# A change to a kernel

A Trainium2 kernel in raw Bass. Each change is traced through the code before it is run; then its result is given, and at the end why.

## The inputs

From the reference program:

~~~python
kernel_name = 'mk_seq_postln_d1_jaxref_r8_995574'
_drawn_inputs = setup_inputs
def setup_inputs(seed: int=0):
    np.random.seed(seed)
    _w = jnp.asarray
    def _L0_attn_setup():
        import jax, jax.numpy as jnp
        import numpy as np
        B, S, DM = (2, 256, 256)
        H, KVH, HD = (16, 4, 128)
        REP = H // KVH
        ROPE_BASE = 10000.0
        EPS = 1e-06
        def _rope_tables(seq_len, dim):
            inv_freq = 1.0 / ROPE_BASE ** (jnp.arange(0, dim, 2, dtype=jnp.float32) / dim)
            t = jnp.arange(seq_len, dtype=jnp.float32)
            freqs = jnp.outer(t, inv_freq)
            emb = jnp.concatenate([freqs, freqs], -1)
            return (jnp.cos(emb), jnp.sin(emb))
        def _rotate_half(x):
            d = x.shape[-1] // 2
            return jnp.concatenate([-x[..., d:], x[..., :d]], axis=-1)
        key = jax.random.key(seed)
        k0, k1, k2, k3, k4 = jax.random.split(key, 5)
        w = lambda k, o, i: jax.random.normal(k, (o, i), jnp.float32) * (1.0 / np.sqrt(i))
        return {'x': jax.random.normal(k0, (B, S, DM), jnp.float32), 'Wq': w(k1, H * HD, DM), 'Wk': w(k2, KVH * HD, DM), 'Wv': w(k3, KVH * HD, DM), 'Wo': w(k4, DM, H * HD)}
    _L0_attn_in = _L0_attn_setup()
    def _L0_ffn_setup():
        import jax, jax.numpy as jnp
        import numpy as np
        D_MODEL = 256
        HIDDEN = int(2 * D_MODEL * 4 / 3)
        def ternary_quant(w):
            s = jnp.mean(jnp.abs(w))
            q = jnp.clip(jnp.round(w / s), -1.0, 1.0) * s
            return w + jax.lax.stop_gradient(q - w)
        key = jax.random.key(seed)
        k0, k1, k2, k3 = jax.random.split(key, 4)
        x = jax.random.normal(k0, (4, 512, D_MODEL), dtype=jnp.float32)
        std_in = 1.0 / np.sqrt(D_MODEL)
        std_h = 1.0 / np.sqrt(HIDDEN)
        w1 = jax.random.uniform(k1, (HIDDEN, D_MODEL), jnp.float32, -std_in, std_in)
        w3 = jax.random.uniform(k2, (HIDDEN, D_MODEL), jnp.float32, -std_in, std_in)
        w2 = jax.random.uniform(k3, (D_MODEL, HIDDEN), jnp.float32, -std_h, std_h)
        return {'x': x, 'w1': w1, 'w3': w3, 'w2': w2}
    _L0_ffn_in = _L0_ffn_setup()
    _d = {'L0_attn_x': _L0_attn_in['x'], 'L0_attn_Wq': _L0_attn_in['Wq'], 'L0_attn_Wk': _L0_attn_in['Wk'], 'L0_attn_Wv': _L0_attn_in['Wv'], 'L0_attn_Wo': _L0_attn_in['Wo'], 'L0_ffn_w1': _L0_ffn_in['w1'], 'L0_ffn_w3': _L0_ffn_in['w3'], 'L0_ffn_w2': _L0_ffn_in['w2']}
    _x0 = _d['L0_attn_x']
    _d['L0_attn_x'] = jax.random.normal(jax.random.fold_in(jax.random.key(seed), 1), (1, 1024, 256), dtype=_x0.dtype)
    del _x0
    return _d
def setup_inputs(seed=0):
    import zlib
    import numpy as np
    out = dict(_drawn_inputs(seed))
    spreads = {}
    factors = {}
    for name, (base, spread) in spreads.items():
        noise = np.random.default_rng([zlib.crc32(name.encode()), seed]).standard_normal(out[name].shape)
        drawn = base * np.exp(spread * noise) if base else spread * noise
        out[name] = jnp.asarray(drawn.astype(out[name].dtype))
    for name, factor in factors.items():
        out[name] = (out[name] * factor).astype(out[name].dtype)
    return out
~~~

## The kernel

This version passes the check below. Parts that the changes do not touch are left out, as marked.

~~~python
from contextlib import ExitStack
import numpy as np
import concourse.bass as bass
from concourse import mybir
P = 128
F32 = mybir.dt.float32
F32R = mybir.dt.float32r
ALU = mybir.AluOpType
ACT = mybir.ActivationFunctionType
S, DM = 1024, 256
HEADS, KV_HEADS, HD = 16, 4, 128
REP = HEADS // KV_HEADS
HIDDEN = int(2 * DM * 4 / 3)
ROPE_BASE = 10000.0
DEN_EPS = 1e-6
LN_EPS = 1e-5
CHUNKS = S // P
KT = DM // P
GROUPS = KV_HEADS
GW = REP * HD
VW = HD + 1
VS = HD + 2
HALF = HD // 2
HALVES = 2
HALF_S = S // HALVES
TILES = HALF_S // P
HC = -(-HIDDEN // P)
HW = HIDDEN // HC + 1
HID = [min(HW, HIDDEN - j * HW) for j in range(HC)]
ROPE_W = HALF + HD
PIECE = KT * GW
LOOP = 4
FFN_LOOP = 12
class Stage:
    def __init__(self, sem, per, whole):
# ... lines 36 to 41 stand in the diff
            return ctx.enter_context(nc.sbuf_tensor(name, shape, dt))
        def sem(name):
            return ctx.enter_context(nc.semaphore(name))
        def stage(name, per=1, whole=LOOP):
            return Stage(sem(name), per, whole)
# ... lines 47 to 50 left out
        x_all = sb("x_all", [P, CHUNKS, DM])
        xt_all = sb("xt_all", [P, KT, S])
        raw = sb("raw", [P, 3 * PIECE])
        w_hi = sb("w_hi", [P, KT * 6 * GW], F32R)
# ... lines 55 to 57 left out
        N1, N2 = KT * HIDDEN, HC * DM
        raw_ffn = sb("raw_ffn", [P, 2 * N1 + N2])
        raw1 = raw_ffn[:, 0:N1]
        raw3 = raw_ffn[:, N1:2 * N1]
        raw2 = raw_ffn[:, 2 * N1:]
        waste = raw[:, 0:N2]
# ... lines 64 to 94 left out
        neg_half = sb("neg_half", [P, TILES])
        x1t_hi = sb("x1t_hi", [P, KT, S], F32R)
        x1t_lo = sb("x1t_lo", [P, KT, S], F32R)
        mv2 = sb("mv2", [P, TILES, 2])
        stats2 = sb("stats2", [P, TILES, 6])
        veps2 = sb("veps2", [P, TILES])
        rstd2 = sb("rstd2", [P, TILES])
        shift2 = sb("shift2", [P, TILES])
        ones = sb("ones", [P, P])
        wsum = sb("wsum", [P, 4])
        scale = sb("scale", [P, 12])
# ... lines 106 to 111 stand in the diff
        w_lo_u = w_lo[:, :].rearrange("p (u k n) -> p u k n", u=6, k=KT)
        tanh_h = [rc[0], rc[1]]
        gate_a = rs[0]
        gate = [rs[1], k_rot]
        ps = ctx.enter_context(nc.psum_tensor("ps", [P, 8, 512], F32))
        proj_ps = [ps[:, 0, :], ps[:, 1, :]]
        turn_ps = ps[:, 2, :]
        score_ps = ps[:, 3, :]
        o_ps = ps[:, 4:6, 0:2 * VS].rearrange("p b (h w) -> p b h w", w=VS)
# ... lines 121 to 128 stand in the diff
        s_xt = sem("other_xt_loaded")
        s_x = sem("x_loaded")
        s_w = [sem(f"weight_slot_loaded{i}") for i in range(len(slots))]
# ... lines 132 to 140 left out
        p_q = stage("q_projected", GROUPS)
# ... lines 142 to 150 left out
        a_q = stage("q_exp_relu", GROUPS)
# ... lines 152 to 156 left out
        a_x1 = stage("x1_high_split")
        a_abs = sem("w1_w2_summed")
        v_x = stage("x_low_split")
        v_kr = stage("k_multiplied")
        v_qr = stage("q_multiplied", GROUPS)
# ... lines 162 to 164 left out
        v_pr = stage("probs_ready", GROUPS)
# ... lines 166 to 169 left out
        v_al = stage("attn_low_split", GROUPS)
        v_y = stage("residual_added")
        v_bs = stage("stats_ready")
        v_mv = stage("mean_ready")
        v_ve = stage("variance_ready")
        v_x1 = stage("x1_ready")
# ... lines 176 to 182 stand in the diff
        g_ql = stage("q_low_split", GROUPS)
        g_rs = stage("rstd_ready")
        g_x1 = stage("x1_kept")
        f_h = stage("h1_h3_ready", HC, FFN_LOOP)
        f_y = stage("y2_added", HC, FFN_LOOP)
        f_th = stage("tanh_ready", HC, FFN_LOOP)
        f_gh = stage("gate_high_split", HC, FFN_LOOP)
        f_a = stage("gate_silu_ready", HC, FFN_LOOP)
        f_g = stage("gate_ready", HC, FFN_LOOP)
        f_gl = stage("gate_low_split", HC, FFN_LOOP)
# ... lines 193 to 201 stand in the diff
        H0, H1 = 0, FFN_LOOP
        def start_at_one_round(eng, *stages):
            for st in stages:
# ... lines 205 to 212 stand in the diff
        IN_SLOT = [["k", 0], ["v", 1], [2], [3]]
        ROTATED_IN_SLOT = [["k", 0], [1], [2], [3]]
# ... lines 215 to 217 left out
        for u in UNITS:
            src = wd[u] if u in wd else wq_t[:, u * GW:(u + 1) * GW]
# ... lines 220 to 236 left out
                eng.wait_ge(v_wlo, BY_DVE.index(i) + 1)
        def bank(u):
# ... lines 239 to 244 stand in the diff
        block = ctx.enter_context(nc.Block())
        @block.sync
        def _(sp):
            xt_src = x_t.rearrange("(k p) s -> p k s", p=P)
            early = 2 * P + ROPE_W
            def wait_used(i):
                wait_low_split(sp, i)
                if i < NU:
                    st = {"k": p_k, "v": p_v}.get(UNITS[i], p_q)
                    sp.wait_ge(st.sem, st.done(0, 0 if st is not p_q else UNITS[i]))
# ... lines 255 to 267 left out
            sp.dma_start(x_all[:, :, :], x_seq.rearrange("(c p) d -> p c d", p=P)).then_inc(s_x, 16)
# ... lines 269 to 271 left out
            sp.dma_start(raw1.rearrange(kn, k=KT), w1_t.rearrange("(k p) n -> p k n", p=P)).then_inc(s_w1, 16)
            sp.dma_start(raw3.rearrange(kn, k=KT), w3_t.rearrange("(k p) n -> p k n", p=P)).then_inc(s_w3, 16)
            full = (HC - 1) * HW
            sp.dma_start(raw2[0:HW, 0:(HC - 1) * DM].rearrange("p (j n) -> p j n", n=DM),
                         w2_t[0:full, :].rearrange("(j p) n -> p j n", p=HW)).then_inc(s_w2, 16)
            sp.dma_start(raw2[0:HID[-1], (HC - 1) * DM:], w2_t[full:HIDDEN, :]).then_inc(s_w2, 16)
            for half in (H0, H1):
                for s in range(TILES):
                    sp.wait_ge(f_o.sem, f_o.done(half, s))
                    row = half // FFN_LOOP * TILES + s
                    sp.dma_start(out[row * P:(row + 1) * P, :], x_all[:, row, :]).then_inc(s_out, 16)
            sp.wait_ge(s_out, 16 * CHUNKS)
        @block.tensor
        def _(pe):
            start_at_one_round(pe, p_k, p_v, p_q, p_qt, p_kt, p_sc, p_o, p_at, p_y, p_x1t, f_h, f_y)
            def project(c, u):
                if u == "k":
                    pe.wait_ge(a_x.sem, a_x.done(c))
                    pe.wait_ge(v_x.sem, v_x.done(c))
                    pe.wait_ge(v_qr.sem, v_qr.done(c - LOOP, 2))
                elif u == 0:
                    pe.wait_ge(v_qr.sem, v_qr.done(c, -1))
                elif u == "v":
                    pe.wait_ge(v_kr.sem, v_kr.done(c))
                elif u == 1:
                    pe.wait_ge(v_qr.sem, v_qr.done(c, 0))
                elif u == 2:
                    pe.wait_ge(a_v.sem, a_v.done(c))
                else:
                    pe.wait_ge(v_qr.sem, v_qr.done(c, 1))
# ... lines 302 to 308 left out
            def project_first(i):
# ... lines 310 to 313 left out
                elif u == 1:
                    pe.wait_ge(v_qr.sem, v_qr.done(0, 0))
                elif u == 2:
                    pe.wait_ge(a_v.sem, a_v.done(0))
                elif u == 3:
                    pe.wait_ge(v_qr.sem, v_qr.done(0, 1))
# ... lines 320 to 323 left out
            def turn_q(c, g, first=False):
# ... lines 325 to 329 left out
                else:
                    pe.wait_ge(a_q.sem, a_q.done(c, g - 1))
# ... lines 332 to 335 left out
            def turn_k(c, par, first=False):
                pe.wait_ge(v_kf.sem, v_kf.done(c))
                pe.wait_ge(a_q.sem, a_q.done(c, 0 if first else -1))
                for g in range(GROUPS):
                    last = nc.tensor.transpose(turn_ps[:, g * P:(g + 1) * P],
                                               kf[par][:, g * HD:(g + 1) * HD], ident)
                ends(last, p_kt)
            def scores(c, g, par):
# ... lines 344 to 347 left out
                pe.wait_ge(v_pr.sem, v_pr.done(c, g - 1))
                parts = [(kt_lo, q_hi), (kt_hi, q_hi), (kt_hi, q_lo)]
                for n, (kp, qp) in enumerate(parts):
                    last = nc.tensor.matmul(score_ps, kp[par][:, g * P:(g + 1) * P], qp[:, :],
                                            start=(n == 0), stop=(n == 2))
                ends(last, p_sc)
            def attend(c, g, par, no_state=False, last_chunk=False):
                pe.wait_ge(v_pr.sem, v_pr.done(c, g))
# ... lines 356 to 359 left out
                for h in range(REP):
                    o = o_ps[:, h // 2, h % 2, 0:VW]
                    last = nc.tensor.matmul(o, probs[:, h * P:(h + 1) * P], v1[par][:, g, 0:VW],
                                            start=True, stop=no_state)
                    if not no_state:
                        last = nc.tensor.matmul(o, qf[g % 2][:, h * P:(h + 1) * P], state[:, g, 0:VW],
                                                start=False, stop=True)
                if not last_chunk:
                    last = nc.tensor.matmul(upd_ps, kf[par][:, g * HD:(g + 1) * HD],
                                            v1[par][:, g, 0:VW], start=True, stop=True)
                ends(last, p_o)
# ... lines 371 to 377 stand in the diff
                                               attn[:, h * HD:(h + 1) * HD], ident)
                ends(last, p_at)
            def out_project(c, g):
                pe.wait_ge(v_al.sem, v_al.done(c, g))
                if g == 0:
                    pe.wait_ge(v_y.sem, v_y.done(c, -1))
                for h in range(REP):
                    hh = g * REP + h
                    parts = [(at_lo, wo_hi), (at_hi, wo_hi), (at_hi, wo_lo)]
                    for n, (ap, wp) in enumerate(parts):
                        last = nc.tensor.matmul(y_ps, ap[:, h * P:(h + 1) * P], wp[:, hh, :],
                                                start=(hh == 0 and n == 0),
                                                stop=(hh == HEADS - 1 and n == 2))
                if g == GROUPS - 1:
                    ends(last, p_y)
# ... lines 393 to 403 stand in the diff
                at = half // FFN_LOOP * HALF_S
                n = HID[j]
                for T, dst in zip((T1, T3), h_ps[pair]):
                    for k in range(KT):
                        for m, xp in enumerate([x1t_lo, x1t_hi]):
                            last = nc.tensor.matmul(dst[0:n, :], T[:, k, j * HW:j * HW + n],
                                                    xp[:, k, at:at + HALF_S],
# ... lines 411 to 423 stand in the diff
                if not first:
                    turn_attn(*before(c, g))
# ... lines 426 to 453 left out
            pe.wait_ge(a_abs, 3)
            pe.wait_ge(v_abs, 1)
            pe.wait_ge(v_pr.sem, v_pr.done(0, 3))
            nc.tensor.matmul(score_ps[:, 0:4], ones[:, :], wsum[:, :], start=True, stop=True).then_inc(p_sum, 1)
            pe.wait_ge(v_scale, 2)
# ... lines 459 to 463 left out
            for g in range(GROUPS):
                if g < GROUPS - 1:
# ... lines 466 to 492 stand in the diff
            turn_x1(C7)
            down(H0, HC - 2)
            down(H0, HC - 1)
# ... lines 496 to 506 stand in the diff
                    pe.wait_ge(f_r.sem, f_r.done(H0, TILES - 1))
                if j >= 2:
                    down(H1, j - 2)
            down(H1, HC - 2)
            down(H1, HC - 1)
        @block.scalar
        def _(act):
            start_at_one_round(act, a_x, a_q, a_qh, a_k, a_kt, a_v, a_at, a_x1, f_th, f_gh, f_o)
            def copy(out_ap, in_ap):
                return nc.scalar.activation(out_ap, in_ap, ACT.Copy)
            def split_x(c):
                if c is not LOOP:
                    act.wait_ge(p_q.sem, p_q.done(c, -1))
                ends(copy(xc_hi[:, :, :], xt_all[:, :, rows_of(c)]), a_x)
            def split_weight(i):
                act.wait_ge(s_w[i % len(slots)], 16 * (i // len(slots) + 1))
                copy(split_piece(i)[0], raw_piece(i)).then_inc(s_whi, 1)
# ... lines 524 to 540 left out
            def copy_v(c, par):
                act.wait_ge(p_v.sem, p_v.done(c))
                act.wait_ge(p_o.sem, p_o.done(c - 2 * LOOP, GROUPS - 1))
                ends(copy(v1[par][:, :, 0:HD], bank("v").rearrange("p (g d) -> p g d", g=GROUPS)), a_v)
            def split_kt(c, par):
                act.wait_ge(p_kt.sem, p_kt.done(c))
                ends(copy(kt_hi[par][:, :], turn_ps), a_kt)
            def split_attn(c, g):
                act.wait_ge(p_at.sem, p_at.done(c, g))
# ... lines 550 to 557 stand in the diff
                    split_x(c + LOOP)
                q_parts(*nxt)
# ... lines 560 to 571 left out
            def sum_w1():
# ... lines 573 to 576 left out
                nc.scalar.activation(waste[:, 0:N1], raw1, ACT.Abs, accum_out=wsum[:, 0:1]).then_inc(a_abs, 1)
            def sum_w2():
                full, p, q = (HC - 1) * DM, HID[0], HID[-1]
                act.wait_ge(s_w2, 32)
                act.wait_ge(a_abs, 1)
                nc.scalar.activation(waste[0:p, 0:full], raw2[0:p, 0:full], ACT.Abs,
                                     accum_out=wsum[0:p, 2:3]).then_inc(a_abs, 1)
# ... lines 584 to 608 stand in the diff
            k_parts(0)
            copy_v(0, 0)
# ... lines 611 to 632 left out
            for g in range(GROUPS):
# ... lines 634 to 638 left out
                if g == 1:
                    act.wait_ge(g_q.sem, g_q.done(C7, 3))
# ... lines 641 to 668 stand in the diff
                               v_al, v_y, v_bs, v_mv, v_ve, v_x1, v_xl, f_a, f_g, f_gl, f_r, f_bs,
                               f_mv, f_ve, f_nb)
            def split_x(c):
                dve.wait_ge(a_x.sem, a_x.done(c))
                ends(nc.vector.tensor_tensor(xc_lo[:, :, :], xt_all[:, :, rows_of(c)],
                                             xc_hi[:, :, :].bitcast(F32), ALU.subtract), v_x)
            def split_weight(i):
                hi, lo = split_piece(i)
                dve.wait_ge(s_whi, i + 1)
                nc.vector.tensor_tensor(lo, raw_piece(i), hi.bitcast(F32), ALU.subtract).then_inc(v_wlo, 1)
            def rotate(c, u):
# ... lines 680 to 683 left out
                else:
                    dve.wait_ge(p_q.sem, p_q.done(c, u))
# ... lines 686 to 691 left out
                src = bank(u).rearrange("p (a e) -> p a e", e=HALF)
# ... lines 693 to 696 left out
                last = nc.vector.tensor_tensor(rs[b][:, :].rearrange(halves, t=2, e=HALF),
# ... lines 698 to 709 left out
            def make_qf(c, g):
                dve.wait_ge(a_q.sem, a_q.done(c, g))
# ... lines 712 to 722 left out
            def normalise(c, g, last_chunk=False):
                dve.wait_ge(p_o.sem, p_o.done(c, g))
                ends(nc.vector.tensor_scalar(den[:, :].rearrange("p (b h) -> p b h", b=2),
                                             o_ps[:, :, :, HD], DEN_EPS, None, ALU.add), v_de)
                if not last_chunk:
                    ends(nc.vector.tensor_tensor(state[:, g, 0:VW], upd_ps, state[:, g, 0:VW],
                                                 ALU.add), v_st)
                dve.wait_ge(v_de.sem, v_de.done(c, g))
                ends(nc.vector.reciprocal(rden[:, :], den[:, :]), v_rden)
                dve.wait_ge(v_rden.sem, v_rden.done(c, g))
                dve.wait_ge(p_at.sem, p_at.done(c, g - 1))
                rb = rden[:, :].rearrange("p (b h) -> p b h", b=2).unsqueeze(3).to_broadcast([P, 2, 2, HD])
                ends(nc.vector.tensor_tensor(attn[:, :].rearrange("p (b h d) -> p b h d", b=2, h=2),
                                             o_ps[:, :, :, 0:HD], rb, ALU.mult), v_at)
            def split_attn(c, g):
# ... lines 738 to 748 stand in the diff
                ends(nc.vector.bn_aggr(mv[:, :], stats[:, :]), v_mv)
                dve.wait_ge(v_mv.sem, v_mv.done(c))
                ends(nc.vector.tensor_scalar(veps[:, :], mv[:, 1:2], LN_EPS, None, ALU.add), v_ve)
            def make_x1(c):
                dve.wait_ge(g_rs.sem, g_rs.done(c))
                dve.wait_ge(p_x1t.sem, p_x1t.done(c, -1))
                dve.wait_ge(g_x1.sem, g_x1.done(c, -1))
                ends(nc.vector.tensor_scalar(x1c[:, :], res[:, :], mv[:, 0:1], rstd[:, :],
# ... lines 757 to 764 stand in the diff
                dve.wait_ge(s_set, 2)
                nc.vector.tensor_reduce(wsum[:, 1:2], raw3, mybir.AxisListType.X, ALU.add,
                                        apply_absolute_value=True).then_inc(v_abs, 1)
            def slot(c, g, par, first=False, x1=True, weights=(), sum_weights=False):
# ... lines 769 to 783 left out
                    rotate(c + LOOP, u)
                if g == 2:
# ... lines 786 to 808 stand in the diff
                if j:
                    dve.wait_ge(f_g.sem, f_g.done(half, j - 1))
                ends(nc.vector.scalar_tensor_tensor(gate_a[0:n, :], tanh_h[j % 2][0:n, :], 1.0,
                                                    h_ps[pair][0][0:n, :], ALU.add, ALU.mult), f_a)
# ... lines 813 to 839 stand in the diff
            nc.vector.memset(ones[:, :], 1.0)
            nc.vector.memset(neg_half[:, :], -0.5).then_inc(s_set, 1)
# ... lines 842 to 868 left out
            nc.vector.tensor_scalar(scale[:, 0:3], score_ps[:, 0:3], inv, None, ALU.mult).then_inc(v_scale, 1)
            dve.wait_ge(v_scale, 1)
            nc.vector.scalar_tensor_tensor(scale[:, 2:3], score_ps[:, 3:4], inv, scale[:, 2:3],
                                           ALU.mult, ALU.add).then_inc(v_scale, 1)
            dve.wait_ge(v_scale, 2)
            nc.vector.tensor_scalar(scale[:, 3:6], scale[:, 0:3], 0.5, None, ALU.mult)
            nc.vector.tensor_scalar(scale[:, 8:11], scale[:, 0:3], -0.5, None, ALU.mult)
            nc.vector.tensor_scalar(scale[:, 6:7], scale[:, 0:1], 0.5, None, ALU.mult)
            nc.vector.tensor_scalar(scale[:, 7:8], scale[:, 0:1], scale[:, 1:2], 0.5, ALU.mult,
                                    ALU.mult).then_inc(v_scale, 1)
            with dve.Fori(LOOP, C7 - 2 * LOOP + 1, 2 * LOOP) as c:
                for g in range(GROUPS):
# ... lines 881 to 944 stand in the diff
            def split_weight(i):
                hi, lo = split_piece(i)
                pool.wait_ge(s_whi, i + 1)
                nc.gpsimd.tensor_tensor(lo, raw_piece(i), hi.bitcast(F32), ALU.subtract).then_inc(g_wlo, 1)
            def add_rotation(c, u):
                b = PRODUCTS[u]
                if u == "k":
                    pool.wait_ge(v_kr.sem, v_kr.done(c))
                    pool.wait_ge(a_k.sem, a_k.done(c, -1))
                    dst, st = k_rot, g_k
                else:
                    pool.wait_ge(v_qr.sem, v_qr.done(c, u))
                    pool.wait_ge(p_qt.sem, p_qt.done(c - LOOP, u))
                    dst, st = q_rot[u], g_q
                ends(nc.gpsimd.tensor_tensor(dst[:, :], rc[b][:, :], rs[b][:, :], ALU.add), st)
            def q_low(c, g):
                pool.wait_ge(a_qh.sem, a_qh.done(c, g))
                ends(nc.gpsimd.tensor_tensor(q_lo[:, :], qf[g % 2][:, :], q_hi[:, :].bitcast(F32),
                                             ALU.subtract), g_ql)
            def power(c):
                pool.wait_ge(v_ve.sem, v_ve.done(c))
                ends(nc.gpsimd.tensor_tensor(rstd[:, :], veps[:, :], neg_half[:, 0:1], ALU.pow), g_rs)
            def keep_x1(c):
# ... lines 968 to 973 stand in the diff
                    add_rotation(c + LOOP, u)
                if g == 0 and not first:
# ... lines 976 to 987 left out
            slot(0, 1, x1=False)
            split_weight(8)
# ... lines 990 to 1012 stand in the diff
    angle = np.outer(np.arange(S, dtype=np.float32), inv_freq).astype(np.float32)
    cos, sin = np.cos(angle), np.sin(angle)
# ... lines 1015 to 1037 left out
~~~

## The check

Each version is built for the chip and then run in the instruction-level simulator with its race detector on. The run must end, and the outputs must be finite and agree with the reference within bounds. A version can fail by a data race, a semaphore race, a deadlock, NaN or inf, wrong values, a read of memory that it has not written, or a refusal by the build. The simulator fills memory that was never written with NaN and refuses most reads of bytes that still belong to an earlier tile.

## Change 1, to the kernel above

~~~diff
--- before.py
+++ after.py
@@ -36,6 +36,8 @@
         self.sem, self.step, self.whole = sem, whole // per, whole
     def done(self, base, k=0):
         return base + self.whole + (k + 1) * self.step
+    def part_done(self, base, k, part):
+        return base + self.whole + k * self.step + (part + 1) * (self.step // 2)
 def build(nc, x_seq, x_t, wq_t, wk_t, wv_t, wo_t, w1_t, w3_t, w2_t, tables, out):
     with ExitStack() as ctx:
         def sb(name, shape, dt=F32):
@@ -106,6 +108,8 @@
         T1 = w_hi[:, 0:N1].rearrange("p (k n) -> p k n", k=KT)
         T3 = w_hi[:, N1:2 * N1].rearrange("p (k n) -> p k n", k=KT)
         T2 = w_hi[:, 2 * N1:2 * N1 + N2].rearrange("p (j n) -> p j n", j=HC)
+        below1, below2 = waste[:, 0:N1], waste[:, 0:N2]
+        below3 = w_hi[:, 2 * N1 + N2:3 * N1 + N2]
         g_hi = w_lo[:, 0:HC * HALF_S].rearrange("p (j n) -> p j n", j=HC)
         g_lo = w_lo[:, HC * HALF_S:2 * HC * HALF_S].rearrange("p (j n) -> p j n", j=HC)
         w_hi_u = w_hi[:, :].rearrange("p (u k n) -> p u k n", u=6, k=KT)
@@ -121,8 +125,9 @@
         upd_ps = ps[:, 4, 2 * VS:2 * VS + VW]
         at_ps = ps[:, 6, :]
         y_ps = ps[:, 7, 0:DM]
-        h_ps = [(ps[:, 0, :], ps[:, 1, :]), (ps[:, 6, :], ps[:, 7, :])]
-        y2_ps = [ps[:, b, 0:DM] for b in (4, 5, 2, 3)]
+        h_ps = [(ps[:, 0, :], ps[:, 1, :]), (ps[:, 2, :], ps[:, 3, :])]
+        y2_ps = [ps[:, b, 0:DM] for b in (4, 5, 6, 7)]
+        last_x1t_ps = ps[:, 0, 0:DM]
         s_const = sem("first_tables_loaded")
         s_rope = sem("other_tables_loaded")
         s_xt0 = sem("first_xt_loaded")
@@ -176,7 +181,7 @@
         v_xl = stage("x1_low_split")
         v_abs = sem("w3_summed")
         v_scale = sem("weight_scales_ready")
-        v_neg = sem("below_ready")
+        g_neg = sem("below_ready")
         v_t = sem("ternary_ready")
         g_k = stage("k_rotated")
         g_q = stage("q_rotated", GROUPS)
@@ -193,9 +198,9 @@
         f_r = stage("y2_residual_added", TILES, FFN_LOOP)
         f_bs = stage("y2_stats_ready", TILES, FFN_LOOP)
         f_mv = stage("y2_mean_ready", TILES, FFN_LOOP)
-        f_ve = stage("y2_variance_ready", 1, FFN_LOOP)
-        f_rs = stage("y2_rstd_ready", 1, FFN_LOOP)
-        f_nb = stage("y2_shift_ready", 1, FFN_LOOP)
+        f_ve = stage("y2_variance_ready", 2, FFN_LOOP)
+        f_rs = stage("y2_rstd_ready", 2, FFN_LOOP)
+        f_nb = stage("y2_shift_ready", 2, FFN_LOOP)
         f_o = stage("out_ready", TILES, FFN_LOOP)
         s_out = sem("out_stored")
         C6, C7 = (CHUNKS - 2) * LOOP, (CHUNKS - 1) * LOOP
@@ -205,8 +210,8 @@
                 eng.sem_inc(st.sem, st.whole)
         def skip_first_chunk(eng, *stages):
             start_at_one_round(eng, *stages)
-        def ends(inst, st):
-            inst.then_inc(st.sem, st.step)
+        def ends(inst, st, parts=1):
+            inst.then_inc(st.sem, st.step // parts)
         def before(c, g):
             return (c, g - 1) if g else (c - LOOP, GROUPS - 1)
         UNITS = ["k", 0, "v", 1, 2, 3]
@@ -239,6 +244,7 @@
             return proj_ps[UNITS.index(u) % 2]
         def rows_of(c):
             return bass.ds(c * (P // LOOP), P)
+        PARTS = [slice(0, HALF_S // 2), slice(HALF_S // 2, HALF_S)]
         def r2(half, s):
             b = [kf[0], kf[1], probs, attn][half // FFN_LOOP * 2 + s // 2]
             return b[:, (s % 2) * DM:(s % 2 + 1) * DM]
@@ -371,7 +377,7 @@
             def turn_attn(c, g):
                 pe.wait_ge(v_at.sem, v_at.done(c, g))
                 pe.wait_ge(v_al.sem, v_al.done(c, g - 1))
-                if g == 1:
+                if g == (2 if c is C7 else 1):
                     pe.wait_ge(v_xl.sem, v_xl.done(c - LOOP))
                 for h in range(REP):
                     last = nc.tensor.transpose(at_ps[:, h * P:(h + 1) * P],
@@ -393,11 +399,12 @@
             def turn_x1(c):
                 pe.wait_ge(v_x1.sem, v_x1.done(c))
                 if c is C7:
-                    pe.wait_ge(v_al.sem, v_al.done(c, GROUPS - 1))
+                    pe.wait_ge(f_g.sem, f_g.done(H0, HC - 2))
                 else:
-                    pe.wait_ge(v_al.sem, v_al.done(c + LOOP, 0))
+                    pe.wait_ge(v_al.sem, v_al.done(c + LOOP, 1 if c is C6 else 0))
+                dst = last_x1t_ps if c is C7 else at_ps
                 for k in range(KT):
-                    last = nc.tensor.transpose(at_ps[:, k * P:(k + 1) * P],
+                    last = nc.tensor.transpose(dst[:, k * P:(k + 1) * P],
                                                x1c[:, k * P:(k + 1) * P], ident)
                 ends(last, p_x1t)
             def hidden(half, j, pair):
@@ -411,13 +418,20 @@
                                                     start=(k == 0 and m == 0), stop=(k == KT - 1 and m == 1))
                 ends(last, f_h)
             def down(half, j):
-                pe.wait_ge(f_gl.sem, f_gl.done(half, j))
+                in_parts = (half, j) == (H1, HC - 1)
+                if not in_parts:
+                    pe.wait_ge(f_gl.sem, f_gl.done(half, j))
                 n = HID[j]
                 for s in range(TILES):
-                    for m, gp in enumerate([g_lo, g_hi]):
+                    if in_parts and s % 2 == 0:
+                        pe.wait_ge(f_gl.sem, f_gl.part_done(half, j, s // 2))
+                    for m, gp in enumerate([g_hi, g_lo]):
                         last = nc.tensor.matmul(y2_ps[s], gp[0:n, j, s * P:(s + 1) * P], T2[0:n, j, :],
                                                 start=(j == 0 and m == 0), stop=(j == HC - 1 and m == 1))
-                ends(last, f_y)
+                    if in_parts and s % 2:
+                        ends(last, f_y, 2)
+                if not in_parts:
+                    ends(last, f_y)
             def slot(c, g, par, first=False, x1=True, new_w=(), new_wo=()):
                 turn_q(c, g + 1) if g < GROUPS - 1 else turn_q(c + LOOP, 0)
                 scores(c, g, par)
@@ -466,27 +480,29 @@
                     turn_q(C7, g + 1)
                 scores(C7, g, 1)
                 turn_attn(*before(C7, g))
+                if g == 1:
+                    pe.wait_ge(v_t, 2)
+                    pe.wait_ge(v_qr.sem, v_qr.done(C7, 3))
+                elif g:
+                    pe.wait_ge(f_g.sem, f_g.done(H0, g - 2))
                 if g:
-                    pe.wait_ge(f_g.sem, f_g.done(H0, g - 2))
                     hidden(H0, g - 1, 0)
+                if g == 2:
+                    turn_x1(C6)
                 attend(C7, g, 1, last_chunk=True)
                 out_project(*before(C7, g))
-                if g == 0:
-                    pe.wait_ge(v_t, 2)
-                    pe.wait_ge(v_qr.sem, v_qr.done(C7, 3))
-                if g == 1:
-                    turn_x1(C6)
+            pe.wait_ge(a_q.sem, a_q.done(C7, 3))
+            pe.wait_ge(v_pr.sem, v_pr.done(C7, 3))
+            hidden(H0, 3, 1)
+            turn_attn(C7, GROUPS - 1)
             pe.wait_ge(f_g.sem, f_g.done(H0, 2))
-            hidden(H0, 3, 0)
-            turn_attn(C7, GROUPS - 1)
-            pe.wait_ge(f_g.sem, f_g.done(H0, 3))
             hidden(H0, 4, 0)
             out_project(C7, GROUPS - 1)
-            pe.wait_ge(f_g.sem, f_g.done(H0, 4))
-            hidden(H0, 5, 0)
-            pe.wait_ge(a_q.sem, a_q.done(C7, 3))
-            pe.wait_ge(v_pr.sem, v_pr.done(C7, 3))
+            pe.wait_ge(f_g.sem, f_g.done(H0, 3))
+            hidden(H0, 5, 1)
+            pe.wait_ge(v_al.sem, v_al.done(C7, 3))
             pe.wait_ge(v_at.sem, v_at.done(C7, 3))
+            pe.wait_ge(v_y.sem, v_y.done(C7))
             pe.wait_ge(v_t, 4)
             for j in range(HC - 2):
                 down(H0, j)
@@ -496,11 +512,9 @@
             pe.wait_ge(a_x1.sem, a_x1.done(C7))
             pe.wait_ge(v_xl.sem, v_xl.done(C7))
             for j in range(HC):
-                if j == 0:
+                if j == 1:
                     pe.wait_ge(f_g.sem, f_g.done(H0, HC - 1))
-                elif j == 1:
-                    pe.wait_ge(v_y.sem, v_y.done(C7))
-                else:
+                elif j:
                     pe.wait_ge(f_g.sem, f_g.done(H1, j - 2))
                 hidden(H1, j, j % 2)
                 if j == 2:
@@ -550,8 +564,8 @@
                 ends(copy(at_hi[:, :], at_ps), a_at)
             def split_x1(c):
                 act.wait_ge(p_x1t.sem, p_x1t.done(c))
-                ends(copy(x1t_hi[:, :, rows_of(c)],
-                          at_ps[:, 0:DM].rearrange("p (k s) -> p k s", k=KT)), a_x1)
+                src = last_x1t_ps if c is C7 else at_ps[:, 0:DM]
+                ends(copy(x1t_hi[:, :, rows_of(c)], src.rearrange("p (k s) -> p k s", k=KT)), a_x1)
             def slot(c, g, par, first=False, x1=True, sum_weights=False):
                 nxt = (c, g + 1) if g < GROUPS - 1 else (c + LOOP, 0)
                 if g == 0 and not first:
@@ -584,25 +598,29 @@
                 act.wait_ge(a_abs, 2)
                 nc.scalar.activation(waste[0:q, full:N2], raw2[0:q, full:N2], ACT.Abs,
                                      accum_out=wsum[0:q, 3:4]).then_inc(a_abs, 1)
-            def tanh(half, j, pair):
+            def tanh(half, j, pair, cols=slice(0, HALF_S), parts=1):
                 n = HID[j]
                 act.wait_ge(f_h.sem, f_h.done(half, j))
                 if j >= 2:
                     act.wait_ge(f_a.sem, f_a.done(half, j - 2))
-                ends(nc.scalar.activation(tanh_h[j % 2][0:n, :], h_ps[pair][0][0:n, :], ACT.Tanh,
-                                          scale=scale[0:n, 6:7]), f_th)
+                ends(nc.scalar.activation(tanh_h[j % 2][0:n, cols], h_ps[pair][0][0:n, cols], ACT.Tanh,
+                                          scale=scale[0:n, 6:7]), f_th, parts)
             def split_gate(half, j):
                 n = HID[j]
                 act.wait_ge(f_g.sem, f_g.done(half, j))
                 if half == H1:
                     act.wait_ge(f_y.sem, f_y.done(H0, j))
                 ends(copy(g_hi[0:n, j, :], gate[j % 2][0:n, :]), f_gh)
-            def normalise(half):
-                act.wait_ge(f_nb.sem, f_nb.done(half))
-                for s in range(TILES):
-                    row = half // FFN_LOOP * TILES + s
-                    ends(nc.scalar.activation(x_all[:, row, :], r2(half, s), ACT.Identity,
-                                              bias=shift2[:, s:s + 1], scale=rstd2[:, s:s + 1]), f_o)
+            def split_last_gate(part):
+                n, cols = HID[-1], PARTS[part]
+                act.wait_ge(f_g.sem, f_g.part_done(H1, HC - 1, part))
+                act.wait_ge(f_y.sem, f_y.done(H0, HC - 1))
+                ends(copy(g_hi[0:n, HC - 1, cols], gate[(HC - 1) % 2][0:n, cols]), f_gh, 2)
+            def normalise(half, s):
+                act.wait_ge(f_nb.sem, f_nb.done(half, 1 if half == H0 else s // 2))
+                row = half // FFN_LOOP * TILES + s
+                ends(nc.scalar.activation(x_all[:, row, :], r2(half, s), ACT.Identity,
+                                          bias=shift2[:, s:s + 1], scale=rstd2[:, s:s + 1]), f_o)
             skip_first_chunk(act, a_x)
             for i in range(4):
                 split_weight(i)
@@ -641,28 +659,36 @@
                     act.wait_ge(v_scale, 3)
                 if g:
                     tanh(H0, g - 1, 0)
-                if g == 1:
+                if g == 2:
                     split_x1(C6)
                 if g:
                     split_gate(H0, g - 1)
-            tanh(H0, 3, 0)
+            tanh(H0, 3, 1)
             split_attn(C7, GROUPS - 1)
             split_gate(H0, 3)
             tanh(H0, 4, 0)
             split_gate(H0, 4)
-            tanh(H0, 5, 0)
+            tanh(H0, 5, 1)
             split_gate(H0, 5)
             split_x1(C7)
-            for j in range(HC):
+            for j in range(HC - 1):
                 if j <= 1:
                     act.wait_ge(f_a.sem, f_a.done(H0, HC - 2 + j))
                 tanh(H1, j, j % 2)
                 if j >= 1:
                     split_gate(H1, j - 1)
-                if j == 4:
-                    normalise(H0)
-            split_gate(H1, HC - 1)
-            normalise(H1)
+                if j == HC - 2:
+                    normalise(H0, 0)
+                    normalise(H0, 1)
+            for part in range(2):
+                tanh(H1, HC - 1, (HC - 1) % 2, PARTS[part], 2)
+            split_gate(H1, HC - 2)
+            for part in range(2):
+                split_last_gate(part)
+            for s in (2, 3):
+                normalise(H0, s)
+            for s in (0, 1):
+                normalise(H1, s)
         @block.vector
         def _(dve):
             start_at_one_round(dve, v_x, v_kr, v_qr, v_kf, v_kt, v_qf, v_pr, v_rden, v_de, v_at, v_st,
@@ -738,11 +764,12 @@
                 dve.wait_ge(a_at.sem, a_at.done(c, g))
                 ends(nc.vector.tensor_tensor(at_lo[:, :], at_ps, at_hi[:, :].bitcast(F32),
                                              ALU.subtract), v_al)
-            def residual_stats(c):
+            def residual(c):
                 dve.wait_ge(p_y.sem, p_y.done(c))
                 ends(nc.vector.tensor_tensor(res[:, :].rearrange("p (a d) -> p a d", a=1),
                                              y_ps.rearrange("p (a d) -> p a d", a=1),
                                              x_all[:, bass.ds(c // LOOP, 1), :], ALU.add), v_y)
+            def row_stats(c):
                 dve.wait_ge(v_y.sem, v_y.done(c))
                 ends(nc.vector.bn_stats(stats[:, :], res[:, :]), v_bs)
                 dve.wait_ge(v_bs.sem, v_bs.done(c))
@@ -757,8 +784,9 @@
                                              ALU.subtract, ALU.mult), v_x1)
             def split_x1(c):
                 dve.wait_ge(a_x1.sem, a_x1.done(c))
+                src = last_x1t_ps if c is C7 else at_ps[:, 0:DM]
                 ends(nc.vector.tensor_tensor(x1t_lo[:, :, rows_of(c)],
-                                             at_ps[:, 0:DM].rearrange("p (k s) -> p k s", k=KT),
+                                             src.rearrange("p (k s) -> p k s", k=KT),
                                              x1t_hi[:, :, rows_of(c)].bitcast(F32), ALU.subtract), v_xl)
             def sum_w3():
                 dve.wait_ge(s_w3, 16)
@@ -786,23 +814,24 @@
                     split_kt(c + LOOP, 1 - par)
                 normalise(c, g)
                 if g == 0 and not first:
-                    residual_stats(c - LOOP)
+                    residual(c - LOOP)
+                    row_stats(c - LOOP)
                 if g == 1 and x1:
                     split_x1(c - LOOP)
-            def ternary(n, w, t, s):
-                p, width = w.shape
-                if n:
-                    dve.wait_ge(v_t, n)
-                nc.vector.tensor_scalar(waste[0:p, 0:width], w, scale[0:p, 8 + s:9 + s], None,
-                                        ALU.is_lt).then_inc(v_neg, 1)
-                dve.wait_ge(v_neg, n + 1)
-                nc.vector.scalar_tensor_tensor(t, w, scale[0:p, 3 + s:4 + s], waste[0:p, 0:width],
+            def ternary(n, w, t, s, below):
+                dve.wait_ge(g_neg, n)
+                nc.vector.scalar_tensor_tensor(t, w, scale[0:w.shape[0], 3 + s:4 + s], below,
                                                ALU.is_gt, ALU.subtract).then_inc(v_t, 1)
             def gate_low(half, j):
                 n = HID[j]
                 dve.wait_ge(f_gh.sem, f_gh.done(half, j))
                 ends(nc.vector.tensor_tensor(g_lo[0:n, j, :], gate[j % 2][0:n, :],
                                              g_hi[0:n, j, :].bitcast(F32), ALU.subtract), f_gl)
+            def last_gate_low(part):
+                n, j, cols = HID[-1], HC - 1, PARTS[part]
+                dve.wait_ge(f_gh.sem, f_gh.part_done(H1, j, part))
+                ends(nc.vector.tensor_tensor(g_lo[0:n, j, cols], gate[j % 2][0:n, cols],
+                                             g_hi[0:n, j, cols].bitcast(F32), ALU.subtract), f_gl, 2)
             def silu_part(half, j, pair):
                 n = HID[j]
                 dve.wait_ge(f_th.sem, f_th.done(half, j))
@@ -813,27 +842,44 @@
             def make_gate(half, j, pair):
                 n = HID[j]
                 dve.wait_ge(f_a.sem, f_a.done(half, j))
+                if j >= 2 and half == H0:
+                    dve.wait_ge(f_gl.sem, f_gl.done(half, j - 2))
                 ends(nc.vector.scalar_tensor_tensor(gate[j % 2][0:n, :], gate_a[0:n, :], scale[0:n, 7:8],
                                                     h_ps[pair][1][0:n, :], ALU.mult, ALU.mult), f_g)
-            def residual2(half):
-                dve.wait_ge(f_y.sem, f_y.done(half, HC - 1))
-                for s in range(TILES):
+            def last_silu_part(part):
+                n, j, cols = HID[-1], HC - 1, PARTS[part]
+                dve.wait_ge(f_th.sem, f_th.part_done(H1, j, part))
+                dve.wait_ge(f_g.sem, f_g.done(H1, j - 1))
+                ends(nc.vector.scalar_tensor_tensor(gate_a[0:n, cols], tanh_h[j % 2][0:n, cols], 1.0,
+                                                    h_ps[j % 2][0][0:n, cols], ALU.add, ALU.mult), f_a, 2)
+            def last_make_gate(part):
+                n, j, cols = HID[-1], HC - 1, PARTS[part]
+                dve.wait_ge(f_a.sem, f_a.part_done(H1, j, part))
+                ends(nc.vector.scalar_tensor_tensor(gate[j % 2][0:n, cols], gate_a[0:n, cols],
+                                                    scale[0:n, 7:8], h_ps[j % 2][1][0:n, cols],
+                                                    ALU.mult, ALU.mult), f_g, 2)
+            def residual2(half, tiles):
+                for s in tiles:
                     row = half // FFN_LOOP * TILES + s
                     ends(nc.vector.scalar_tensor_tensor(r2(half, s), y2_ps[s], scale[:, 2:3],
                                                         x_all[:, row, :], ALU.mult, ALU.add), f_r)
-            def stats_of_tiles(half):
-                for s in range(TILES):
+            def stats_of_tiles(half, tiles, parts):
+                for s in tiles:
                     dve.wait_ge(f_r.sem, f_r.done(half, s))
                     ends(nc.vector.bn_stats(stats2[:, s, :], r2(half, s)), f_bs)
-                for s in range(TILES):
+                for s in tiles:
                     dve.wait_ge(f_bs.sem, f_bs.done(half, s))
                     ends(nc.vector.bn_aggr(mv2[:, s, :], stats2[:, s, :]), f_mv)
-                dve.wait_ge(f_mv.sem, f_mv.done(half, TILES - 1))
-                ends(nc.vector.tensor_scalar(veps2[:, :], mv2[:, :, 1], LN_EPS, None, ALU.add), f_ve)
-            def shifts(half):
-                dve.wait_ge(f_rs.sem, f_rs.done(half))
-                ends(nc.vector.scalar_tensor_tensor(shift2[:, :], mv2[:, :, 0], -1.0, rstd2[:, :],
-                                                    ALU.mult, ALU.mult), f_nb)
+                dve.wait_ge(f_mv.sem, f_mv.done(half, tiles[-1]))
+                at = slice(tiles[0], tiles[-1] + 1)
+                last = nc.vector.tensor_scalar(veps2[:, at], mv2[:, at, 1], LN_EPS, None, ALU.add)
+                last.then_inc(f_ve.sem, f_ve.step * parts)
+            def shifts(half, tiles, parts):
+                dve.wait_ge(f_rs.sem, f_rs.done(half, tiles[-1] // 2))
+                at = slice(tiles[0], tiles[-1] + 1)
+                last = nc.vector.scalar_tensor_tensor(shift2[:, at], mv2[:, at, 0], -1.0, rstd2[:, at],
+                                                      ALU.mult, ALU.mult)
+                last.then_inc(f_nb.sem, f_nb.step * parts)
             for par in range(2):
                 nc.vector.memset(v1[par][:, :, HD:VS], 1.0)
             nc.vector.memset(state[:, :, :], 0.0)
@@ -881,64 +927,78 @@
                     slot(c, g, 1)
                 for g in range(GROUPS):
                     slot(c + LOOP, g, 0)
-            dve.wait_ge(v_scale, 3)
-            dve.wait_ge(a_abs, 3)
-            ternary(0, raw1, w_hi[:, 0:N1], 0)
             full, at2 = (HC - 1) * DM, 2 * N1
+            q = HID[-1]
             for g in range(GROUPS):
                 mask(C7, g)
                 split_attn(*before(C7, g))
-                if g == 1:
-                    make_x1(C6)
                 if g < GROUPS - 1:
                     make_qf(C7, g + 1)
+                if g == 0:
+                    dve.wait_ge(p_q.sem, p_q.done(C7, 3))
+                    ternary(1, raw1, w_hi[:, 0:N1], 0, below1)
+                if g == 1:
+                    row_stats(C6)
                 if g:
                     silu_part(H0, g - 1, 0)
                     make_gate(H0, g - 1, 0)
-                if g == 0:
-                    ternary(1, raw3, w_hi[:, N1:2 * N1], 1)
+                if g == 2:
+                    split_x1(C6)
                 normalise(C7, g, last_chunk=True)
                 if g == 0:
-                    residual_stats(C6)
+                    residual(C6)
+                    ternary(2, raw3, w_hi[:, N1:2 * N1], 1, below3.bitcast(F32))
                 if g == 1:
-                    split_x1(C6)
-                if g:
-                    gate_low(H0, g - 1)
-                if g == 1:
-                    ternary(2, raw2[0:HW, 0:full], w_hi[0:HW, at2:at2 + full], 2)
-                    ternary(3, raw2[0:HID[-1], full:N2], w_hi[0:HID[-1], at2 + full:at2 + N2], 2)
-            silu_part(H0, 3, 0)
-            make_gate(H0, 3, 0)
+                    make_x1(C6)
+                if g == 2:
+                    ternary(3, raw2[0:HW, 0:full], w_hi[0:HW, at2:at2 + full], 2, below2[0:HW, 0:full])
+                    ternary(4, raw2[0:q, full:N2], w_hi[0:q, at2 + full:at2 + N2], 2, below2[0:q, full:N2])
+            silu_part(H0, 3, 1)
+            make_gate(H0, 3, 1)
             split_attn(C7, GROUPS - 1)
-            gate_low(H0, 3)
             silu_part(H0, 4, 0)
             make_gate(H0, 4, 0)
-            residual_stats(C7)
-            gate_low(H0, 4)
-            silu_part(H0, 5, 0)
-            make_gate(H0, 5, 0)
+            residual(C7)
+            row_stats(C7)
+            silu_part(H0, 5, 1)
+            make_gate(H0, 5, 1)
             make_x1(C7)
-            gate_low(H0, 5)
             split_x1(C7)
-            for j in range(HC):
+            everything, first_two, last_two = range(TILES), (0, 1), (2, 3)
+            for j in range(HC - 1):
                 if j == 0:
+                    dve.wait_ge(g_x1.sem, g_x1.done(C7))
+                    dve.wait_ge(f_y.sem, f_y.done(H0, HC - 1))
+                    residual2(H0, everything)
                     dve.wait_ge(f_g.sem, f_g.done(H0, HC - 1))
                 silu_part(H1, j, j % 2)
+                if j == 0:
+                    dve.wait_ge(f_gl.sem, f_gl.done(H0, HC - 1))
+                make_gate(H1, j, j % 2)
                 if j >= 1:
                     gate_low(H1, j - 1)
-                make_gate(H1, j, j % 2)
                 if j == 0:
-                    dve.wait_ge(g_x1.sem, g_x1.done(C7))
-                    residual2(H0)
-                if j == 2:
-                    stats_of_tiles(H0)
-                if j == 3:
-                    shifts(H0)
-            gate_low(H1, HC - 1)
-            residual2(H1)
-            stats_of_tiles(H1)
+                    stats_of_tiles(H0, everything, 2)
+                if j == 1:
+                    shifts(H0, everything, 2)
+            for part in range(2):
+                last_silu_part(part)
+                last_make_gate(part)
+                if part == 0:
+                    gate_low(H1, HC - 2)
+            for part in range(2):
+                last_gate_low(part)
             dve.wait_ge(f_o.sem, f_o.done(H0, TILES - 1))
-            shifts(H1)
+            for part, tiles in enumerate((first_two, last_two)):
+                dve.wait_ge(f_y.sem, f_y.part_done(H1, HC - 1, part))
+                residual2(H1, tiles)
+                stats_of_tiles(H1, tiles, 1)
+            shifts(H1, first_two, 1)
+            dve.wait_ge(f_rs.sem, f_rs.done(H1, 1))
+            dve.wait_ge(f_o.sem, f_o.done(H1, 1))
+            for s in last_two:
+                ends(nc.vector.tensor_scalar(x_all[:, TILES + s, :], r2(H1, s), mv2[:, s, 0:1],
+                                             rstd2[:, s:s + 1], ALU.subtract, ALU.mult), f_o)
         @block.gpsimd
         def _(pool):
             start_at_one_round(pool, g_k, g_q, g_ql, g_rs, g_x1, f_rs)
@@ -968,6 +1028,14 @@
                 pool.wait_ge(v_x1.sem, v_x1.done(c))
                 ends(nc.gpsimd.tensor_copy(x_all[:, bass.ds(c // LOOP, 1), :],
                                            x1c[:, :].rearrange("p (a d) -> p a d", a=1)), g_x1)
+            def below(w, out, s, n):
+                nc.gpsimd.tensor_scalar(out, w, scale[0:w.shape[0], 8 + s:9 + s], None,
+                                        ALU.is_lt).then_inc(g_neg, 1)
+            def gate_low(j):
+                n = HID[j]
+                pool.wait_ge(f_gh.sem, f_gh.done(H0, j))
+                ends(nc.gpsimd.tensor_tensor(g_lo[0:n, j, :], gate[j % 2][0:n, :],
+                                             g_hi[0:n, j, :].bitcast(F32), ALU.subtract), f_gl)
             def slot(c, g, first=False, x1=True):
                 q_low(c, g + 1) if g < GROUPS - 1 else q_low(c + LOOP, 0)
                 for u in ROTATED_IN_SLOT[g]:
@@ -990,23 +1058,39 @@
             slot(0, 2)
             split_weight(9)
             slot(0, 3)
+            pool.wait_ge(v_scale, 3)
+            pool.wait_ge(a_abs, 3)
+            below(raw1, below1, 0, 1)
             with pool.Fori(LOOP, C7 - 2 * LOOP + 1, 2 * LOOP) as c:
                 for g in range(GROUPS):
                     slot(c, g)
                 for g in range(GROUPS):
                     slot(c + LOOP, g)
+            pool.wait_ge(p_q.sem, p_q.done(C7, 3))
+            below(raw3, below3, 1, 2)
             q_low(C7, 1)
+            q_low(C7, 2)
             power(C6)
-            q_low(C7, 2)
+            pool.wait_ge(v_t, 1)
+            full, q = (HC - 1) * DM, HID[-1]
+            below(raw2[0:HW, 0:full], below2[0:HW, 0:full], 2, 3)
             keep_x1(C6)
             q_low(C7, 3)
+            below(raw2[0:q, full:N2], below2[0:q, full:N2], 2, 4)
+            for j in range(4):
+                gate_low(j)
             power(C7)
+            gate_low(4)
             keep_x1(C7)
-            for half in (H0, H1):
-                pool.wait_ge(f_ve.sem, f_ve.done(half))
-                if half == H1:
-                    pool.wait_ge(f_o.sem, f_o.done(H0, TILES - 1))
-                ends(nc.gpsimd.tensor_tensor(rstd2[:, :], veps2[:, :], neg_half[:, :], ALU.pow), f_rs)
+            gate_low(5)
+            pool.wait_ge(f_ve.sem, f_ve.done(H0, 1))
+            nc.gpsimd.tensor_tensor(rstd2[:, :], veps2[:, :], neg_half[:, :],
+                                    ALU.pow).then_inc(f_rs.sem, 2 * f_rs.step)
+            pool.wait_ge(f_o.sem, f_o.done(H0, TILES - 1))
+            for part in range(2):
+                pool.wait_ge(f_ve.sem, f_ve.done(H1, part))
+                at = slice(2 * part, 2 * part + 2)
+                ends(nc.gpsimd.tensor_tensor(rstd2[:, at], veps2[:, at], neg_half[:, at], ALU.pow), f_rs)
 def shape_tables():
     dim = np.arange(0, HD, 2, dtype=np.float32)
     inv_freq = (np.float32(1.0) / np.float32(ROPE_BASE) ** (dim / np.float32(HD))).astype(np.float32)
~~~

### Trace

1. Hunks in order.
- `Stage.part_done`: a half-step count; `ends(..., parts)`; `PARTS` splits 512 columns in two.
- `below1`, `below2` alias `waste` (in `raw`); `below3` is an F32R slice of `w_hi`.
- PSUM: `h_ps[1]` to banks 2, 3; `y2_ps` to banks 4–7; `last_x1t_ps` in bank 0.
- `v_neg` becomes `g_neg`; `f_ve`, `f_rs`, `f_nb` get per=2.
- PE: `turn_attn`, `turn_x1`, `down` waits; `down` issues `g_hi` before `g_lo`; tail reordered.
- ACT: `tanh` in parts, `split_last_gate`, `normalise` per tile.
- DVE: `residual` and `row_stats` split, `ternary` takes `below`, H0 `gate_low` removed, last tiles in parts.
- Pool: `below`, `gate_low`, `pow` in parts.

2. Numbers. HIDDEN=682, HC=6, HW=114, HID=[114×5, 112], N1=1364, N2=1536, C6=24, C7=28. `below3` is columns 4264..5628 of 6144: clear of T2 (2728..4264), in bounds. A unit of `w_hi_u` is 1024 columns; if u follows `UNITS` (lines left out), `below3` covers q2 and q3. Pool writes it after `pool.wait_ge(p_q.sem, p_q.done(C7, 3))`, 28+4+4=36, the last projection. HC stages have step 2, so a half is 1; TILES stages step 3; the per=2 stages step 6. `f_y.part_done(12,5,p)` is 35 and 36; `f_y` stands at 34 after `down(H1,4)`. The counts agree.

3. Legality. Pool operands are all SBUF. `below` writes `below3` as F32R on GpSimd, and `gate_low` writes `g_lo` in `w_lo` there too. Printed `split_weight` on Pool writes `lo`, whose definition is left out. The Trainium skill does not say whether a GpSimd `tensor_scalar` with `is_lt` and an F32R output builds; this stays a risk. `then_inc` values are whole numbers.

4. `below1` over `raw[:, 0:1364]`. Pool waits `v_scale, 3` and `a_abs, 3`, so the ACT `waste` writes are complete. Could it overwrite a weight piece still being split? ACT already wrote that range under waits in the left-out start of `sum_w1`, and Pool follows ACT through `a_abs`. DVE reads it after `g_neg` 1. Pool rewrites it as `below2` after `pool.wait_ge(v_t, 1)`. The two `below2` parts are disjoint columns, read at `g_neg` 3 and 4. T1 overwrites `w_hi[0:1364]` after the new `dve.wait_ge(p_q.sem, p_q.done(C7, 3))`; T3 follows on DVE and also behind Pool's same wait. Ordered.

5. Semaphores with two producers. `f_gl`: Pool raises it 12→24 in H0, DVE after. DVE passes `f_gl.done(H0, HC - 1)`=24 at j=0, before `gate_low(H1,0)` at j=1. `f_o`: DVE waits `f_o.done(H1, 1)`=30 before adding 33 and 36. `f_ve` goes 12→24 in one increment, waited at 24, 30, 36; `f_rs` and `f_nb` likewise, with `f_nb` waited at 24 and 30 only. No wait is met by two different increments.

6. Cycles in the tail.
- g=0: DVE `ternary(1)`; `ternary(2)` needs Pool's `below3`, which needs only `p_q` 36.
- g=1: PE waits `v_t, 2`, then `hidden(H0,0,0)`. DVE: `make_qf(C7,2)`, `row_stats(C6)`, gate 0, `normalise`, `make_x1(C6)`, which needs `power(C6)`. Pool reaches it after `q_low(C7,2)`, which needs ACT's q split of head group 2; the ACT lines 634–638 are left out, and `make_qf(C7,2)` precedes on DVE.
- g=2: `turn_x1(C6)` waits `v_al.done(C7,1)`, the DVE `split_attn` at the head of g=2. DVE `split_x1(C6)` needs ACT `split_x1(C6)`, after `tanh(H0,1)`; `hidden(H0,1)` precedes the turn on PE.
- g=3: `make_gate(H0,2)` waits `f_gl.done(H0,0)`. Pool's `gate_low(0)` sits behind `q_low(C7,3)`, fed by `make_qf(C7,3)` at g=2. Fine.
- After: `gate_low(3)` needs `make_gate(3)`, issued before `row_stats(C7)`; `power(C7)` then `gate_low(4)`, `keep_x1(C7)`, `gate_low(5)`. `down(H0,5)` does not wait on `residual2`.
No cycle appears in the printed lines.

7. Bank 6 (`at_ps`). `turn_attn` of (C7,1) no longer waits `v_xl.done(C6)`; (C7,2), issued after `turn_x1(C6)`, does. For c=C7, g=1 the x1 turn has not yet happened, so nothing is lost. `c is C7` holds for the small integer 28.

8. Banks 2, 3 for `hidden(H0,3,1)`: waits `a_q.done(C7,3)` and `v_pr.done(C7,3)`. `hidden(H0,5,1)` waits `f_g.done(H0,3)`; `make_gate(3)` follows `silu_part(3)`, which follows the tanh. `last_x1t_ps` in bank 0 waits `f_g.done(H0,4)`, the last pair-0 reader. `hidden(H1,0,0)` follows `a_x1` and `v_xl` of C7; `hidden(H1,1,1)` waits gate 5. `down(H0,0)` into banks 4–7 follows `v_at`, `v_al` and `v_y` of C7; `down(H1,0)` follows `f_r.done(H0,3)`.

9. ACT and DVE in one bank, last j in parts. `h_ps[1][0]` is bank 2. ACT issues `tanh(H1,5,1,PARTS[0],2)` then `tanh(H1,5,1,PARTS[1],2)`. The second waits `f_h` 36 and `f_a.done(H1,3)`=32, both already met. DVE `last_silu_part(0)` waits `f_th.part_done`=35, then reads `h_ps[1][0][0:112, 0:256]` while ACT's second tanh reads `[0:112, 256:512]`. Is anything between them? `f_g.done(H1,4)` comes from DVE itself; ACT's next wait on DVE is `split_gate(H1,4)`, after both parts. The Trainium skill's page "PSUM — Partial Sum Buffer" states that ScalarE and VectorE reading one bank and quadrant at once collide, disjoint columns and read against read included. These two reads are unordered on every schedule. Before the change the whole tanh completed before `silu_part`. A bank conflict.

10. `res`, `mv`, `rstd`. `residual(C7)` writes `res`, read by `make_x1(C6)` on DVE; `split_x1(C6)` waited `a_x1`, which follows `turn_x1(C6)` and so `v_x1.done(C6)`. Closed.

11. `gate` reuse in H1. `gate_low(H1,j-1)` now follows `make_gate(H1,j)`. `make_gate(H1,2)` writes `gate[0]`, read by `gate_low(H1,0)`; between them `shifts` waits `f_rs` and `silu_part(2)` waits `f_g`=28, neither implying `f_gl`=26. The `f_gl` wait is limited to `half == H0`. `tanh(H1,2)` precedes `split_gate(H1,1)` and has no path to `f_gl` either. For j=3, `silu_part(3)` waits `f_g.done(H1,2)`, an instruction issued after `gate_low(H1,0)` but before `gate_low(H1,1)`, which reads `gate[1]`; `make_gate(3)` waits on `silu_part(3)`, a later DVE instruction. In-order completion on DVE would close both. The old order had `gate_low(j-2)` before `make_gate(j-1)` with the same kind of chain. Likely closed. `make_gate(H1,0)` waits 24, covering Pool's reads.

12. `g_lo` in H1 follows `f_gh`, behind ACT's `f_y.done(H0,j)`. `mv2` and `stats2` for H1 follow `f_o.done(H0,3)`; `shift2[0:2]` too. `rstd2` on Pool waits the same. `residual2` part 0 reads banks 4, 5 at `f_y` 35 while PE writes 6, 7. Disjoint.

13. Forecast. Deadlocks, counts and SBUF aliases close on printed lines. The one unordered pair is step 9: ACT's second `tanh` part and DVE's `last_silu_part(0)` in bank 2, unordered on every schedule. The GpSimd F32R write of step 3 would be met earlier, at the build, but is only possible. The expected first failure is the PSUM bank conflict; a pass remains possible if the detector ignores reads of disjoint columns.

Verdict before the run: it fails with a data race (chance of passing: 27 in 100).

### Result

The version failed with a data race.

~~~text
PsumBankConflict: PSUM bank conflict (core 0): DVE READ(ps) and the earlier Activation READ(ps) both use PSUM bank 2, partitions 0-31, and nothing orders them: the earlier instruction is Activation instruction #213 and engine DVE is only synchronized with Activation instructions through #212.
Prior Instruction I-1666 : ACT Activation wait:S[gate_silu_ready]>=32 out=[dt.float32@rope_cos1_set+256:[[512, 112], [1, 256]]] in=[dt.float32@ps_set+1280:[[4096, 112], [1, 256]], 0, dt.float32@scale_set+6:[[12, 112], [1, 1]], 0] func=ActivationFunctionType.Tanh  update:S[tanh_ready]++1
Current Instruction I-2374 : DVE TensorScalarPtr wait:S[gate_ready]>=34 out=[dt.float32@rope_sin0_set:[[512, 112], [1, 256]]] in=[dt.float32@rope_cos1_set:[[512, 112], [1, 256]], 1, dt.float32@ps_set+1024:[[4096, 112], [1, 256]]] op0=AluOpType.add reverse0=False op1=AluOpType.mult reverse1=False apply_transpose=False is_tensor_scalar_addr=False is_scalar_tensor_tensor=True is_tensor_tensor_scan=False negate_second_output=False  update:S[gate_silu_ready]++1
~~~

## Trying a fix

Step 9 found it: prior Activation #213 reads `ps_set+1280`, the second `tanh` part; DVE, synchronized only through #212, reads `ps_set+1024` in `last_silu_part(0)`, both in bank 2. The repair must order DVE's first read after both `tanh` parts.

~~~diff
--- before.py
+++ after.py
@@ -849,5 +849,5 @@
             def last_silu_part(part):
                 n, j, cols = HID[-1], HC - 1, PARTS[part]
-                dve.wait_ge(f_th.sem, f_th.part_done(H1, j, part))
+                dve.wait_ge(f_th.sem, f_th.done(H1, j))
                 dve.wait_ge(f_g.sem, f_g.done(H1, j - 1))
                 ends(nc.vector.scalar_tensor_tensor(gate_a[0:n, cols], tanh_h[j % 2][0:n, cols], 1.0,
~~~

`f_th.done(H1, 5)` is 36, reached only after the second `tanh` part, so ACT has left bank 2 before DVE reads it. That part needs `f_a` at 32, already raised, so no cycle arises. Gate, low split, `down` and the statistics stay in parts. The counts 35 and 36 on `f_a`, `f_g`, `f_gh`, `f_gl`, `f_y`, and 30 and 36 on `f_ve`, `f_rs`, close. The tail has not yet run, which leaves some risk. Chance of passing: 85 in 100.

The patched version passed the check.

The run confirms that one changed wait on `f_th` is enough, and that the tail's counts and aliases pass the check; the patched version was not run on a chip. The patch cures the fault. It gives up the overlap of DVE's first silu part with ACT's second `tanh` part, so splitting that `tanh` no longer releases DVE early. The later stages keep their parts. The order need not run this way, though the try says that it must: ACT's second `tanh` part could instead wait for `f_a.part_done(H1, HC - 1, 0)`, which is 35, so that DVE's first silu part leaves bank 2 first. That version was not run.

## Why change 1 failed

The deciding rule comes from the Trainium skill, "PSUM — Partial Sum Buffer": two engines on one bank and quadrant at once collide, read against read and disjoint columns included. On a chip an overlap raises `PSUM_COLLISION` and the readers mostly get wrong data, so the harm is real (not run). Before the change, `silu_part` waited for the whole `tanh`, which protected this pair of reads, then in bank 6.

The trace in hindsight. Step 9 decided it, naming the bank and the pair. Step 6 is loose in "Pool's `below3`, which needs only `p_q` 36": it also reads `scale`, behind Pool's earlier `v_scale, 3` wait. Steps 2, 4 and 6 rested on left-out lines. Step 11 rested on assumed in-order DVE completion; the patched version keeps those lines, so the checker accepts them. Step 3's doubt is settled for the build: GpSimd `is_lt` into F32R was accepted. Step 13's doubt is settled too: disjoint-column reads are reported.

To carry over. When an instruction that reads or writes PSUM is split into column parts so that another engine can start early, check whether that engine reads or writes the same bank and quadrant while the later part is still unordered. Disjoint columns and read-only access do not make it safe.
